# A change to a kernel

A Trainium2 kernel in raw Bass. Each change is traced through the code before it is run; then its result is given, and at the end why.

## The inputs

From the reference program:

~~~python
kernel_name = 'mk_xattn_seq_d1_seqx_r8_61e8bb'
~~~

The reference program's inputs, by name, type and shape:

~~~text
x: float32 [8, 256, 256]
ctx_2048: float32 [8, 1601, 256]
mask_BxS2_bf1: bool [8, 1601]
L0_xattn_ln1_w: float32 [256]
L0_xattn_ln1_b: float32 [256]
L0_xattn_q_w: float32 [256, 256]
L0_xattn_q_b: float32 [256]
L0_xattn_k_w: float32 [256, 256]
L0_xattn_k_b: float32 [256]
L0_xattn_v_w: float32 [256, 256]
L0_xattn_v_b: float32 [256]
L0_xattn_cproj_w: float32 [256, 256]
L0_xattn_cproj_b: float32 [256]
L0_xattn_ln2_w: float32 [256]
L0_xattn_ln2_b: float32 [256]
L0_xattn_fc_w: float32 [256, 1024]
L0_xattn_fc_b: float32 [1024]
L0_xattn_proj_w: float32 [1024, 256]
L0_xattn_proj_b: float32 [256]
~~~

## The kernel

This version passes the check below. Parts that the changes do not touch are left out, as marked.

~~~python
from contextlib import ExitStack
import numpy as np
import concourse.bass as bass
from concourse import mybir
F32 = mybir.dt.float32
F32R = mybir.dt.float32r
BF16 = mybir.dt.bfloat16
U8 = mybir.dt.uint8
I32 = mybir.dt.int32
ALU = mybir.AluOpType
ACT = mybir.ActivationFunctionType
AX = mybir.AxisListType
P = 128
B, LQ, LK, D = 8, 256, 1601, 256
H, HD = 16, 16
INNER = 4 * D
KC = D // P
TOK = B * LQ // P
QT = LQ // P
KT = -(-LK // P)
KP = KT * P
TAIL = LK - (KT - 1) * P
HG = 4
SLOTS = H // HG
HM = P // HD
VW = HD + 1
NT = [3, 3, 3, 4]
CH = len(NT)
T0 = [sum(NT[:c]) for c in range(CH)]
NK = [min(LK, (T0[c] + NT[c]) * P) - T0[c] * P for c in range(CH)]
NKE = [n + n % 2 for n in NK]
NKM = max(NKE)
CHUNK = [c for c in range(CH) for _ in range(NT[c])]
HALF = P // 2
NJ = HG // 2
MASKROW, MAXROW = 3 * HD, 3 * HD + 1
# ... lines 37 to 42 left out
NTG = B * LQ // TG
TT = TG // P
NI = INNER // P
QG = HG * LQ
PBUF = 4
# ... lines 48 to 53 stand in the diff
          15: (1, 0, 0), 17: (1, 0, 1), 21: (1, 1, 0), 23: (1, 1, 1)}
ROWS_AT = {5: (0, 2), 11: (0, 3), 19: (1, 0), 25: (1, 1)}
TURN_AT = {1: SLOTS - 1, 8: 0, 14: 1, 21: 2}
ATT_AT, CPROJ_AT, XT_AT, Q_AT = 2, 3, 4, 5
XSUMS_AT = {6 + i: 2 * QT + i for i in range(TOK - 2 * QT)}
YN_AT, YT_AT = 13, 16
STRADDLE = (7, 20)
HEAD_K = [(mt, c) for mt in range(2) for c in range(CH)]
HEAD_MAX = [(s, j) for s in range(2) for j in range(NJ)]
# ... lines 63 to 88 left out
def k_use(b, mt, c):
    return HEAD_K.index((mt, c)) if b == 0 else kb_use(b - 1, pair_of(K_AT, (mt, c)))
def v_use(b, kt):
    return HEAD_X.index(f"v{kt}") if b == 0 else xb_use(b - 1, pair_of(V_AT, kt))
# ... lines 93 to 100 left out
def build(nc, x, ctx_t, mask, w_kv, w_qc, fc, pj, cols, rows, ident, out):
    stack = ExitStack()
    with stack:
        def sb(name, shape, dt, where=stack):
            return where.enter_context(nc.sbuf_tensor(name, shape, dt))
        def sem(name):
            return stack.enter_context(nc.semaphore(name))
        k_scr = nc.dram_tensor("k_scr", [B, 2, 2, P, KP], F32).ap()
        v_scr = nc.dram_tensor("v_scr", [B, P, SLOTS, KT * HG * VW], F32).ap()
# ... lines 110 to 113 left out
        O = stack.enter_context(nc.psum_tensor("O", [P, 2, 512], F32))
        MB = stack.enter_context(nc.psum_tensor("MB", [P, 512], F32))
        XB = stack.enter_context(nc.psum_tensor("XB", [P, 512], F32))
        KB = O[:, 1, :]
        idn = sb("idn", [P, P], F32)
        hid = sb("hid", [P, TOK, D], F32)
        good = sb("good", [P, QT, HG], F32)
# ... lines 121 to 124 left out
        mv = sb("mv", [P, TOK, 2], F32)
        rs = sb("rs", [P, 4, TOK], F32)
        mv1 = sb("mv1", [P, TOK, 2], F32)
        rs1 = sb("rs1", [P, 4, TOK], F32)
        cols_s = sb("cols_s", [P, 20], F32)
        rows_s = sb("rows_s", [P, 3, D], F32)
        w_qc_s = sb("w_qc_s", [P, 2, KC, D], F32)
        some = sb("some", [P, B], F32)
# ... lines 133 to 139 stand in the diff
        ones = sb("ones", [2, LQ], F32)
        some_b = sb("some_b", [B, 2], F32)
        ln1_w, ln1_b, ln2_w, ln2_b = (cols_s[:, 2 * i:2 * i + 2] for i in range(4))
# ... lines 143 to 145 left out
        kst = sb("kst", [P, SLOTS, NJ, KP], F32R, mid)
        qst = sb("qst", [P, SLOTS, NJ, LQ], F32R, mid)
        kst_d, qst_d = kst[:].bitcast(F32), qst[:].bitcast(F32)
        mid.close()
        last = ExitStack()
# ... lines 151 to 156 left out
        vsl = sb("vsl", [P, 2, SLOTS, KT, HG * VW], F32)
        pr = sb("pr", [P, PBUF, QG], F32)
        w_raw = pr[:, 0, :].rearrange("p (a k d) -> p a k d", a=2, k=KC)
        mk_u = pr[0:B, 1, :].bitcast(U8)[:, 0:LK]
        mk_f = pr[0:B, 2:4, :].rearrange("p a n -> p (a n)")[:, 0:LK]
        early = ExitStack()
        w_hi = sb("w_hi", [P, 2, KC, D], F32R, early)
        w_lo = sb("w_lo", [P, 2, KC, D], F32R, early)
# ... lines 165 to 176 stand in the diff
        fc_hi = sb("fc_hi", [P, KC, INNER], F32R, late)
        fc_lo = sb("fc_lo", [P, KC, INNER], F32R, late)
        pj_hi = sb("pj_hi", [P, NI, D], F32R, late)
        pj_lo = sb("pj_lo", [P, NI, D], F32R, late)
        y_hi = sb("y_hi", [P, 2, KC, TG], F32R, late)
        y_lo = sb("y_lo", [P, 2, KC, TG], F32R, late)
        late.close()
        yn = fc_raw[:].rearrange("p k (a d) -> p (k a) d", d=D).rearrange("p (a t) d -> p a t d", a=2)
        yT = pj_raw[:].rearrange("p (a k u) d -> p a k (u d)", a=2, k=KC)
# ... lines 186 to 192 stand in the diff
        pads_set, w_split, mask_steps = map(sem, ("pads_set", "w_split", "mask_steps"))
        hi_done, lo_done, kh_done, qh_done, ql_done = map(sem, ("hi_done", "lo_done", "kh_done", "qh_done", "ql_done"))
        ln_steps, ln_root = sem("ln_steps"), sem("ln_root")
        good_steps, good_ready, flag_done = map(sem, ("good_steps", "good_ready", "flag_done"))
        xn_done, xb_done, xagain_done = map(sem, ("xn_done", "xb_done", "xagain_done"))
        o_zeroed, again_zeroed = sem("o_zeroed"), sem("again_zeroed")
        mlpw_hi, mlpw_lo = sem("mlpw_hi"), sem("mlpw_lo")
        kb_ready, kb_taken, mb_ready, mb_taken, xb_ready, xb_taken = map(
            sem, ("kb_ready", "kb_taken", "mb_ready", "mb_taken", "xb_ready", "xb_taken"))
        ONE = 1
        def section(name):
            s = Section()
            s.slot_in = [sem(f"{name}_slot_in{i}") for i in range(SLOTS)]
            s.mrow_in = [sem(f"{name}_mrow_in{i}") for i in range(SLOTS)]
            s.scores_done = sem(f"{name}_scores_done")
            s.exp_done = sem(f"{name}_exp_done")
            s.o_ready = sem(f"{name}_o_ready")
            s.o_taken = sem(f"{name}_o_taken")
            s.rec_done = sem(f"{name}_rec_done")
            s.h_steps = sem(f"{name}_h_steps")
            s.var_done = sem(f"{name}_var_done")
            s.root_done = sem(f"{name}_root_done")
            s.rstd_steps = sem(f"{name}_rstd_steps")
            s.yn_done = sem(f"{name}_yn_done")
            s.yt_ready = sem(f"{name}_yt_ready")
            s.yt_done = sem(f"{name}_yt_done")
            s.yhi_done = sem(f"{name}_yhi_done")
            s.ylo_done = sem(f"{name}_ylo_done")
            s.fc_ready = sem(f"{name}_fc_ready")
            s.g_done = sem(f"{name}_g_done")
            s.ghi_done = sem(f"{name}_ghi_done")
            s.glo_done = sem(f"{name}_glo_done")
            s.pj_ready = sem(f"{name}_pj_ready")
            s.ob_half = sem(f"{name}_ob_half")
            s.ob_done = sem(f"{name}_ob_done")
            s.out_done = [sem(f"{name}_out_done{i}") for i in range(2)]
            return s
        first = section("first")
        whole = section("whole")
        max_ready, max_taken, mx_done, x_ready, x_taken = map(
            sem, ("max_ready", "max_taken", "mx_done", "x_ready", "x_taken"))
        USES = HG * len(ALLKEYS) + 1
        XU = SLOTS + 2
        HEAD = TOK - QT
        XA_VAR = 4 * QT + 1
        XB0 = XA_VAR + 5
        XB_VAR = XB0 + 2 * (TOK - 2 * QT) + 1
        def failed(eng):
            eng.wait_ge(flag_done, 1)
            return eng.If(eng.value_load(flag[0:1, 0:1], min_val=0, max_val=1) < 1)
        block = stack.enter_context(nc.Block())
# ... lines 244 to 252 stand in the diff
                              ).then_inc(s_.slot_in[s], 16)
                eng.dma_start(kst_d[r0 + MASKROW:r0 + MASKROW + 1, s, :, 0:LK],
                              mask_scr[bass.ds(b, 1), :].unsqueeze(1).broadcast_to([1, NJ, LK])
                              ).then_inc(s_.slot_in[s], 16)
                for r, copies in ((0, 2), (1, 1)):
                    eng.dma_start(qst_d[r0 + 2 * HD * r:r0 + 2 * HD * r + copies * HD, s, :, :].rearrange("p j q -> p (j q)"),
                                  q_scr[bass.ds(b, 1), s // 2, r].rearrange("o (d h) q -> o d (h q)", h=HM)[
                                      :, :, h0 * LQ:(h0 + NJ) * LQ].broadcast_to([copies, HD, NJ * LQ])
# ... lines 261 to 276 stand in the diff
                    sp.dma_start(q_scr[b, mt].rearrange("r p q -> p r q"), qpart[:, mt, :, :].bitcast(F32)
                                 ).then_inc(q_out, 16)
            def send_rows(s_, b, s):
                for g_ in range(2):
                    r = g_ * HALF + MAXROW
                    sp.dma_start(qst_d[r:r + 1, s, :, :], mrow[NJ * g_:NJ * g_ + NJ, s % 2, :].bitcast(F32)
                                 ).then_inc(s_.mrow_in[s], 16)
# ... lines 284 to 302 stand in the diff
            load_ctx(sp, 0, 1)
            load_ctx(sp, 0, 2)
            sp.dma_start(w_qc_s[:], w_qc).then_inc(wqc_in, 16)
            load_ctx(sp, 0, 3)
            sp.dma_start(hid[:, 2 * QT:TOK, :], x[2 * QT:TOK].rearrange("n p d -> p n d")).then_inc(xrest_in, 16)
            sp.wait_ge(mask_steps, 4)
            sp.dma_start(some_scr.rearrange("o b -> b o"), some_b[:, 1:2]).then_inc(some_out, 16)
            sp.dma_start(mask_scr, mk_f).then_inc(mask_out, 16)
            sp.wait_ge(some_out, 16)
            sp.dma_start(some[:], some_scr[0].partition_broadcast(P)).then_inc(some_in, 16)
            sp.wait_ge(pads_set, 3)
            for r0 in (0, HALF):
                sp.dma_start(kst_d[r0 + MASKROW:r0 + MASKROW + 1, :, :, LK:KP].rearrange("p s j t -> p (s j) t"),
                             ones[0:1, 0:KP - LK].unsqueeze(1).broadcast_to([1, SLOTS * NJ, KP - LK])).then_inc(ones_in, 16)
                sp.dma_start(kst_d[r0 + MAXROW:r0 + MAXROW + 1, :, :, :].rearrange("p s j (n t) -> p (s j n) t", t=P),
                             ones[1:2, 0:P].unsqueeze(1).broadcast_to([1, SLOTS * NJ * KT, P])).then_inc(ones_in, 16)
                sp.dma_start(qst_d[r0 + MASKROW:r0 + MASKROW + 1, :, :, :].rearrange("p s j t -> p (s j) t"),
                             ones[1:2, 0:LQ].unsqueeze(1).broadcast_to([1, SLOTS * NJ, LQ])).then_inc(ones_in, 16)
# ... lines 321 to 342 stand in the diff
                first_rows(b, 2)
# ... lines 344 to 371 stand in the diff
                    sp.wait_ge(s_.ob_done, t + 1)
                    sp.dma_start(out[t * P:(t + 1) * P, :], ob[:, t % 2, :]).then_inc(s_.out_done[t % 2], 16)
                for i in range(2):
                    sp.wait_ge(s_.out_done[i], 16 * TOK // 2)
            store_out(first)
            with failed(sp):
                for s in range(SLOTS):
                    sp.sem_inc(whole.mrow_in[s], ONE)
                sp.wait_ge(v_out, 16 * B)
                sp.dma_start(hid[:], x.rearrange("n p d -> p n d")).then_inc(xagain_in, 16)
                with sp.Fori(0, B) as b:
                    sp.wait_ge(whole.h_steps, ONE + b)
                    for s in range(SLOTS):
                        fill(sp, whole, b, s)
                        sp.dma_start(vsl[:, 0, s, :, :].rearrange("p t w -> p (t w)"),
                                     v_scr[bass.ds(b, 1), :, s, :].rearrange("o p w -> (o p) w")).then_inc(whole.slot_in[s], 16)
                    for s in range(SLOTS):
                        sp.wait_ge(max_taken, ONE + USES * (SLOTS * b + s + 1))
                        send_rows(whole, b, s)
                store_out(whole)
        @block.gpsimd
        def _(pool):
            nc.gpsimd.memset(ones[:], 1.0).then_inc(pads_set, 1)
            pool.wait_ge(pads_set, 1)
            nc.gpsimd.memset(ones[0:1, :], -MASKED).then_inc(pads_set, 1)
# ... lines 397 to 403 stand in the diff
                nc.gpsimd.memset(vsl[64:TAIL, par, :, KT - 1, :], 1.0).then_inc(pads_set, 1)
                pool.wait_ge(pads_set, before + 3)
            def c_high(b, c):
# ... lines 407 to 409 left out
            def c_low(b, c):
                pool.wait_ge(hi_done, CH * b + c + 1)
                n = NKE[c]
                nc.gpsimd.tensor_tensor(c_lo[:, c, :, 0:n], cT[:, c, :, 0:n], c_hi[:, c, :, 0:n].bitcast(F32),
                                        ALU.subtract).then_inc(lo_done, 1)
            def x_bias(b):
                pool.wait_ge(xn_done, b + 1)
# ... lines 417 to 427 stand in the diff
                for c in range(CH):
                    pool.wait_ge(kb_ready, k_use(b - 1, 1, c) + 1)
                    pool.wait_ge(xb_ready, v_use(b - 1, T0[c] + NT[c] - 1) + 1)
                    c_high(b, c)
                    c_low(b, c)
                x_bias(b)
            pool.wait_ge(mlpw_in, 32)
            nc.gpsimd.tensor_copy(fc_hi[:], fc_raw[:]).then_inc(mlpw_hi, 1)
            nc.gpsimd.tensor_copy(pj_hi[:], pj_raw[:]).then_inc(mlpw_hi, 1)
            pool.wait_ge(mlpw_hi, 2)
            nc.gpsimd.tensor_tensor(fc_lo[:], fc_raw[:], fc_hi[:].bitcast(F32), ALU.subtract).then_inc(mlpw_lo, 1)
            nc.gpsimd.tensor_tensor(pj_lo[:], pj_raw[:], pj_hi[:].bitcast(F32), ALU.subtract).then_inc(mlpw_lo, 1)
            def y_low(s_):
                for c in range(NTG):
                    pool.wait_ge(s_.yhi_done, c + 1)
                    if c >= 2:
                        pool.wait_ge(s_.fc_ready, NI * (c - 1))
                    nc.gpsimd.tensor_tensor(y_lo[:, c % 2], yT[:, c % 2], y_hi[:, c % 2].bitcast(F32),
                                            ALU.subtract).then_inc(s_.ylo_done, 1)
            y_low(first)
            with failed(pool):
                pool.wait_ge(xagain_in, 16)
                nc.gpsimd.tensor_tensor(hid[:], hid[:], bc_s.unsqueeze(1).broadcast_to([P, TOK, D]), ALU.add
                                        ).then_inc(xagain_done, 1)
                y_low(whole)
        @block.scalar
        def _(act):
            act.dma_start(mk_u, mask).then_inc(mask_in, 16)
            act.dma_start(cols_s[:], cols).then_inc(cols_in, 16)
            act.dma_start(rows_s[:], rows.partition_broadcast(P)).then_inc(rows_in, 16)
            act.dma_start(idn[:], ident).then_inc(idn_in, 16)
            def high(c):
                act.wait_ge(ctx_in[c], 16)
                nc.scalar.activation(c_hi[:, c, :, 0:NKE[c]], cT[:, c, :, 0:NKE[c]], ACT.Copy).then_inc(hi_done, 1)
            def x_root(t0, t1, steps):
                act.wait_ge(ln_steps, steps)
                nc.scalar.activation(rs1[:, 1, t0:t1], rs1[:, 0, t0:t1], ACT.Sqrt).then_inc(ln_root, 1)
# ... lines 465 to 467 left out
            def exponential(s_, b, n):
                act.wait_ge(s_.scores_done, STEPS * b + n + 1)
                nc.scalar.activation(pr[:, n % PBUF, :], S[:, 2 * (n % 2):2 * (n % 2) + 2, :]
                                     .rearrange("p a n -> p (a n)"), ACT.Exp).then_inc(s_.exp_done, 1)
            def y_t(s_, c):
                for k in range(KC):
                    act.wait_ge(s_.yt_ready, KC * c + k + 1)
# ... lines 475 to 478 left out
            def gelus(s_):
                for c in range(NTG):
                    for i in range(NI):
# ... lines 482 to 485 left out
                        nc.scalar.activation(g[:, j % 2, :], S[:, j % 4, :], ACT.Gelu_apprx_tanh,
                                             bias=fcb_s[:, i:i + 1]).then_inc(s_.g_done, 1)
                        if i == 6 and c + 1 < NTG:
# ... lines 489 to 502 stand in the diff
                        h_root(first, 0, 0, HEAD)
                    if b == B - 1 and n == 2 * YT_AT + 4:
                        act.wait_ge(mlpw_lo, 2)
# ... lines 506 to 516 left out
        def _(dve):
            for s_ in (first, whole):
                dve.sem_inc(s_.h_steps, ONE)
            dve.sem_inc(max_taken, ONE)
            dve.sem_inc(x_taken, ONE)
            dve.sem_inc(whole.o_taken, ONE)
            dve.wait_ge(wkv_in, 16)
            nc.vector.tensor_copy(w_hi[:], w_raw).then_inc(w_split, 1)
# ... lines 525 to 532 stand in the diff
                nc.vector.tensor_scalar(mk_f, mk_f, some_b[:, 0:1], MASKED, ALU.subtract, ALU.mult).then_inc(mask_steps, 1)
                nc.vector.tensor_scalar(some_b[:, 1:2], some_b[:, 0:1], SCALE, None, ALU.mult).then_inc(mask_steps, 1)
            def newton(rs_, steps, before, root, roots):
                dve.wait_ge(root, roots)
                nc.vector.reciprocal(rs_[2], rs_[1]).then_inc(steps, 1)
                dve.wait_ge(steps, before + 1)
                nc.vector.tensor_tensor(rs_[3], rs_[0], rs_[2], ALU.mult).then_inc(steps, 1)
                dve.wait_ge(steps, before + 2)
                nc.vector.tensor_tensor(rs_[3], rs_[3], rs_[2], ALU.mult).then_inc(steps, 1)
                dve.wait_ge(steps, before + 3)
                nc.vector.tensor_scalar(rs_[3], rs_[3], -0.5, 1.5, ALU.mult, ALU.add).then_inc(steps, 1)
                dve.wait_ge(steps, before + 4)
                nc.vector.tensor_tensor(rs_[2], rs_[2], rs_[3], ALU.mult).then_inc(steps, 1)
                dve.wait_ge(steps, before + 5)
            def x_stats(n):
                nc.vector.bn_stats(st[:, n, :], hid[:, n, :]).then_inc(ln_steps, 1)
            def x_moments(t0, t1, steps):
                dve.wait_ge(ln_steps, steps)
                for n in range(t0, t1):
                    nc.vector.bn_aggr(mv1[:, n, :], st[:, n, :]).then_inc(ln_steps, 1)
                dve.wait_ge(ln_steps, steps + t1 - t0)
                nc.vector.tensor_scalar(rs1[:, 0, t0:t1], mv1[:, t0:t1, 1], EPS, None, ALU.add).then_inc(ln_steps, 1)
            def x_normalise(b):
                for q in range(QT):
                    n = QT * b + q
                    last = nc.vector.tensor_scalar(xn[:, q, :], hid[:, n, :], mv1[:, n, 0:1], rs1[:, 2, n:n + 1],
                                                   ALU.subtract, ALU.mult)
# ... lines 560 to 568 stand in the diff
                dve.wait_ge(kh_done, u + 1)
                nc.vector.scalar_tensor_tensor(out=kpart[:, i, 1, 0:n], in0=KB[:, 0:n], scalar=bk_s[:, mt:mt + 1],
                                               in1=kpart[:, i, 0, 0:n].bitcast(F32), op0=ALU.add, op1=ALU.subtract
                                               ).then_inc(kb_taken, 1)
            def v_evac(b, kt):
                m = TAIL if kt == KT - 1 else P
                if kt == 0:
                    dve.wait_ge(pads_set, 7 if b == 0 else 10)
                    if b >= 2:
                        dve.wait_ge(v_out, 16 * (b - 1))
                dve.wait_ge(xb_ready, v_use(b, kt) + 1)
                nc.vector.tensor_tensor(
                    vsl[0:m, b % 2, :, kt, :].rearrange("p s (h w) -> p s h w", w=VW)[:, :, :, 0:HD],
                    XB[0:m, 0:D].rearrange("p (s h d) -> p s h d", s=SLOTS, d=HD),
                    bv_s[0:m, :].rearrange("p (s h d) -> p s h d", s=SLOTS, d=HD), ALU.add).then_inc(xb_taken, 1)
            def xt_evac(use):
                dve.wait_ge(xb_ready, use + 1)
# ... lines 586 to 588 left out
                last.then_inc(xb_taken, 1)
            def q_evac(b, use):
                dve.wait_ge(some_in, 16)
                dve.wait_ge(xb_ready, use + 1)
# ... lines 593 to 595 left out
                last.then_inc(xb_taken, 1)
                if b > 0:
                    dve.wait_ge(q_out, 32 * b)
                dve.wait_ge(xb_taken, use + 1)
                nc.vector.tensor_copy(qpart[:, :, 0, :], qf[:]).then_inc(qh_done, 1)
# ... lines 601 to 603 left out
            def max_evac(s, j, kb, mb):
# ... lines 605 to 608 left out
                nc.vector.tensor_reduce(mx[:, s % 2, :, NJ + j], KB.rearrange("p (q k) -> p q k", q=QT), AX.X, ALU.max,
                                        negate=True).then_inc(kb_taken, 1)
            def rows_evac(b, s, mb):
                if b > 0 or s >= 2:
                    dve.wait_ge(first.mrow_in[(s + 2) % SLOTS], 32 * (b if s < 2 else b + 1))
                dve.wait_ge(mb_ready, mb + 1)
# ... lines 615 to 621 stand in the diff
                if s_ is first:
                    dve.wait_ge(good_steps, n + 1)
                    nc.vector.scalar_tensor_tensor(out=good[:], in0=ot[:, :, :, HD], scalar=LARGE, in1=good[:],
                                                   op0=ALU.is_lt, op1=ALU.mult).then_inc(good_steps, 1)
                dve.wait_ge(s_.rec_done, n + 1)
                return nc.vector.tensor_tensor(
                    att[:, :, s * HG * HD:(s + 1) * HG * HD].rearrange("p q (h d) -> p q h d", d=HD),
                    ot[:, :, :, 0:HD], rec[:].unsqueeze(3).broadcast_to([P, QT, HG, HD]), ALU.mult)
            def divide(b, s, use):
                dve.wait_ge(xb_ready, use + 1)
                quotient(first, SLOTS * b + s, s).then_inc(xb_taken, 1)
            def att_evac(use):
                dve.wait_ge(xb_ready, use + 1)
                nc.vector.tensor_copy(attT[:].rearrange("p k q -> p (k q)"), XB[:, :]).then_inc(xb_taken, 1)
# ... lines 636 to 640 left out
            def hidden(b, use):
                rows_ = slice(QT * b, QT * b + QT)
                dve.wait_ge(xb_done, b + 1)
                dve.wait_ge(xb_ready, use + 1)
                nc.vector.tensor_tensor(hid[:, rows_, :], XB[:, :].rearrange("p (q d) -> p q d", q=QT), hid[:, rows_, :],
                                        ALU.add).then_inc(xb_taken, 1)
                dve.wait_ge(xb_taken, use + 1)
                h_stats(first, b)
            def moments(s_, t0, t1, before):
                for n in range(t0, t1):
                    nc.vector.bn_aggr(mv[:, n, :], st[:, n, :]).then_inc(s_.rstd_steps, 1)
                dve.wait_ge(s_.rstd_steps, before + t1 - t0)
                nc.vector.tensor_scalar(rs[:, 0, t0:t1], mv[:, t0:t1, 1], EPS, None, ALU.add).then_inc(s_.var_done, 1)
            def rs_rows(r, t0, t1):
                return [r[:, i, t0:t1] for i in range(4)]
            def normalise(s_, t):
                if t >= 2:
                    dve.wait_ge(s_.yt_ready, KC * (t - 1))
# ... lines 659 to 662 left out
            def y_high(s_, c):
                dve.wait_ge(s_.yt_done, KC * (c + 1))
# ... lines 665 to 679 left out
            def checked():
                dve.wait_ge(good_steps, SLOTS * B + 1)
                nc.vector.tensor_reduce(good_p[:], good[:], AX.XY, ALU.min).then_inc(good_steps, 1)
                dve.wait_ge(good_ready, 1)
                nc.vector.tensor_reduce(good_all[:], MB[0:1, 0:P], AX.X, ALU.min).then_inc(good_steps, 1)
                dve.wait_ge(good_steps, SLOTS * B + 3)
                nc.vector.tensor_copy(flag[:], good_all[:]).then_inc(flag_done, 1)
            def mlp(s_):
                for c in range(NTG):
# ... lines 689 to 705 left out
                    for t in range(TT):
                        n = TT * c + t
                        dve.wait_ge(s_.pj_ready, n + 1)
                        if n >= 2:
                            dve.wait_ge(s_.out_done[n % 2], 16 * (n // 2))
                        nc.vector.tensor_tensor(ob[:, n % 2, :], O[:, n % 2, 0:D], pjb_s, ALU.add).then_inc(s_.ob_half, 1)
# ... lines 712 to 736 stand in the diff
            for c in range(CH):
                k_evac(0, 1, c)
                head(3 + c)
            head(7)
            max_evac(0, 0, len(HEAD_K), 0)
            head(8)
            max_evac(0, 1, len(HEAD_K) + 1, 1)
            head(9)
# ... lines 745 to 751 left out
            def units(b, p):
# ... lines 753 to 805 left out
            def all_maxima(n, s):
# ... lines 807 to 814 left out
                nc.vector.tensor_copy(mrow[:, s % 2, :], MB[0:HG, 0:LQ]).then_inc(max_taken, 1)
            with failed(dve):
                nc.vector.memset(O[:, 0, 0:LQ], 0.0).then_inc(again_zeroed, 1)
                dve.wait_ge(xagain_done, 1)
                with dve.Fori(0, B) as b:
                    for s in range(SLOTS):
# ... lines 821 to 827 stand in the diff
                    nc.vector.tensor_copy(attT[:].rearrange("p k q -> p (k q)"), XB[:, :]).then_inc(x_taken, 1)
                    dve.wait_ge(x_ready, XU * b + SLOTS + 2)
                    rows_ = bass.ds(QT * b, QT)
                    nc.vector.tensor_tensor(hid[:, rows_, :], XB[:, :].rearrange("p (q d) -> p q d", q=QT), hid[:, rows_, :],
                                            ALU.add).then_inc(x_taken, 1)
                    dve.wait_ge(x_taken, ONE + XU * (b + 1))
                    h_stats(whole, b)
                dve.wait_ge(whole.h_steps, ONE + B)
# ... lines 836 to 841 left out
        def _(pe):
# ... lines 843 to 850 left out
            def k_unit(b, mt, c):
                n, cut = NKE[c], slice(mt * P, (mt + 1) * P)
                if mt == 0:
                    pe.wait_ge(lo_done, CH * b + c + 1)
                bank_free(kb_taken, k_use(b, mt, c))
                product3(KB[:, 0:n], [(w_hi[:, 0, k, cut], w_lo[:, 0, k, cut]) for k in range(KC)],
                         [(c_hi[:, c, k, 0:n], c_lo[:, c, k, 0:n]) for k in range(KC)]).then_inc(kb_ready, 1)
            def v_unit(b, kt):
                c, m = CHUNK[kt], TAIL if kt == KT - 1 else P
                cut = slice((kt - T0[c]) * P, (kt - T0[c]) * P + m)
                pe.wait_ge(lo_done, CH * b + c + 1)
                bank_free(xb_taken, v_use(b, kt))
                product3(XB[0:m, 0:D], [(c_hi[:, c, k, cut], c_lo[:, c, k, cut]) for k in range(KC)],
                         [(w_hi[:, 1, k, :], w_lo[:, 1, k, :]) for k in range(KC)]).then_inc(xb_ready, 1)
# ... lines 865 to 914 left out
            def scores(b, n):
                s, kt = divmod(n, KT)
                if kt == 0:
                    pe.wait_ge(first.mrow_in[s], 32 * (b + 1))
                if STEPS * b + n >= 2:
                    pe.wait_ge(first.exp_done, STEPS * b + n - 1)
                score_products(s, kt, n).then_inc(first.scores_done, 1)
            def values(b, n):
                s, kt = divmod(n, KT)
                if n == 0:
                    pe.wait_ge(xb_taken, v_use(b, KT - 1) + 1)
                if kt == 0 and SLOTS * b + s > 0:
                    pe.wait_ge(first.o_taken, SLOTS * b + s)
                pe.wait_ge(first.exp_done, STEPS * b + n + 1)
                last = value_products(b % 2, s, kt, n)
                if kt == KT - 1:
# ... lines 931 to 937 stand in the diff
                    for q in range(QT):
                        last = nc.tensor.transpose(XB[:, k * LQ + q * P:k * LQ + (q + 1) * P],
                                                   att[:, q, k * P:(k + 1) * P], idn[:])
                return last
            def cproj_products():
                for q in range(QT):
                    for k in range(KC):
                        last = nc.tensor.matmul(XB[:, q * D:(q + 1) * D], attT[:, k, q * P:(q + 1) * P],
                                                w_qc_s[:, 1, k, :], start=k == 0, stop=k == KC - 1)
                return last
            def turn_o(b, s, use):
                pe.wait_ge(first.o_taken, SLOTS * b + s + 1)
# ... lines 950 to 957 left out
            def turn_y(s_, t):
                for i in range(TT):
                    pe.wait_ge(s_.yn_done, TT * t + i + 1)
                    for k in range(KC):
                        if t >= 1 and i == 0:
                            pe.wait_ge(s_.yt_done, KC * (t - 1) + k + 1)
# ... lines 964 to 967 left out
            def ending(i):
# ... lines 969 to 976 left out
                elif i == 4:
                    pe.wait_ge(xb_taken, XB_END + 3)
            def mlp(s_):
                for c in range(NTG):
                    pe.wait_ge(s_.ylo_done, c + 1)
                    for i in range(NI):
# ... lines 983 to 986 left out
                        product3(S[:, j % 4, :], [(fc_hi[:, k, cut], fc_lo[:, k, cut]) for k in range(KC)],
                                 [(y_hi[:, c % 2, k, :], y_lo[:, c % 2, k, :]) for k in range(KC)]).then_inc(s_.fc_ready, 1)
# ... lines 989 to 992 left out
                        if s_ is first and c == 1 and i == 7:
                            pe.wait_ge(first.yt_done, KC * (c + 2))
                            pe.wait_ge(good_steps, SLOTS * B + 2)
                            nc.tensor.matmul(MB[0:1, 0:P], good_p[:], idn[:], start=True, stop=True).then_inc(good_ready, 1)
                    for t in range(TT):
                        n = TT * c + t
                        if s_ is first and n < 2:
                            pe.wait_ge(first.o_taken, SLOTS * B)
# ... lines 1001 to 1010 left out
                        last.then_inc(s_.pj_ready, 1)
            pe.sem_inc(whole.exp_done, ONE)
# ... lines 1013 to 1039 left out
            pe.wait_ge(o_zeroed, 1)
            def units(b, p):
# ... lines 1042 to 1046 left out
                if p in TURN_AT and (b > 0 or p > 1):
                    if b == B - 1 and p > YT_AT:
                        pe.wait_ge(first.yt_done, KC)
# ... lines 1050 to 1063 left out
                if b == B - 1 and p == YT_AT:
                    pe.wait_ge(mb_taken, MB_END)
                    pe.wait_ge(xb_taken, xb_use(b, p))
                    turn_y(first, 0)
            for b in range(B):
                for p in range(PAIRS):
                    for n in (2 * p, 2 * p + 1):
                        scores(b, n)
                    before = [(b, n - 2) if n >= 2 else (b - 1, STEPS + n - 2) for n in (2 * p, 2 * p + 1)]
# ... lines 1073 to 1083 left out
            def all_maxima(n, b, s):
                pe.wait_ge(whole.slot_in[s], 16 * (FILLS + 1) * (b + 1))
                for h in range(HG):
                    g_, j = h // NJ, h % NJ
# ... lines 1088 to 1095 left out
            with failed(pe):
                pe.wait_ge(again_zeroed, 1)
                with pe.Fori(0, B) as b:
                    for s in range(SLOTS):
                        all_maxima(SLOTS * b + s, b, s)
                        pe.wait_ge(whole.mrow_in[s], ONE + 32 * (b + 1))
                        for kt in range(KT):
                            n = KT * s + kt
                            pe.wait_ge(whole.exp_done, STEPS * b + n + ONE)
                            score_products(s, kt, n).then_inc(whole.scores_done, 1)
                            pe.wait_ge(whole.exp_done, STEPS * b + n + 1 + ONE)
# ... lines 1107 to 1152 left out
~~~

## The check

Each version is built for the chip and then run in the instruction-level simulator with its race detector on. The run must end, and the outputs must be finite and agree with the reference within bounds. A version can fail by a data race, a semaphore race, a deadlock, NaN or inf, wrong values, a read of memory that it has not written, or a refusal by the build. The simulator fills memory that was never written with NaN and refuses most reads of bytes that still belong to an earlier tile.

## Change 1, to the kernel above

~~~diff
--- before.py
+++ after.py
@@ -48,6 +48,8 @@
 STEPS = SLOTS * KT
 PAIRS = STEPS // 2
 SAMPLE = 256
+KBUF = 4
+CTX_AT = [24, 28, 32, 36]
 K_AT = {0: (0, 0), 2: (0, 1), 4: (0, 2), 6: (0, 3), 8: (1, 0), 10: (1, 1), 12: (1, 2), 14: (1, 3)}
 V_AT = {0: 0, 6: 1, 7: 2, 9: 3, 10: 4, 11: 5, 12: 6, 13: 7, 15: 8, 16: 9, 17: 10, 18: 11, 19: 12}
 MAX_AT = {1: (0, 2, 0), 3: (0, 2, 1), 7: (0, 3, 0), 9: (0, 3, 1),
@@ -133,7 +135,7 @@
         mx = sb("mx", [P, 2, QT, HG], F32)
         mxp = sb("mxp", [P, QT, HG, 4], F32)
         mrow = sb("mrow", [HG, 2, LQ], F32R)
-        osb = sb("osb", [P, 2, LQ], F32)
+        osb = sb("osb", [P, LQ], F32)
         rec = sb("rec", [P, QT, HG], F32)
         att = sb("att", [P, QT, D], F32)
         attT = sb("attT", [P, KC, LQ], F32)
@@ -165,12 +167,11 @@
         c_hi = sb("c_hi", [P, CH, KC, NKM], F32R, early)
         cT = sb("cT", [P, CH, KC, NKM], F32, early)
         c_lo = sb("c_lo", [P, CH, KC, NKM], F32R, early)
-        kpart = sb("kpart", [P, 2, 2, NKM], F32R, early)
-        qf = sb("qf", [P, 2, LQ], F32, early)
+        kpart = sb("kpart", [P, KBUF, 2, NKM], F32R, early)
         qpart = sb("qpart", [P, 2, 2, LQ], F32R, early)
         xn = sb("xn", [P, QT, D], F32, early)
-        xT = sb("xT", [P, KC, LQ], F32, early)
         early.close()
+        qf, xT = xn, attT
         late = ExitStack()
         fc_raw = sb("fc_raw", [P, KC, INNER], F32, late)
         pj_raw = sb("pj_raw", [P, NI, D], F32, late)
@@ -186,7 +187,7 @@
         cols_in, rows_in, wkv_in, wqc_in, idn_in, x_in, xrest_in, mask_in = map(
             sem, ("cols_in", "rows_in", "wkv_in", "wqc_in", "idn_in", "x_in", "xrest_in", "mask_in"))
         ctx_in = [sem(f"ctx_in{c}") for c in range(CH)]
-        k_out = [sem(f"k_out{i}") for i in range(2)]
+        k_out = [sem(f"k_out{i}") for i in range(KBUF)]
         v_out, q_out = sem("v_out"), sem("q_out")
         mask_out, some_out, some_in, ones_in, mlpw_in, xagain_in = map(
             sem, ("mask_out", "some_out", "some_in", "ones_in", "mlpw_in", "xagain_in"))
@@ -244,9 +245,9 @@
         def load_ctx(eng, b, c):
             eng.dma_start(cT[:, c, :, 0:NK[c]], ctx_t[b, :, :, T0[c] * P:T0[c] * P + NK[c]].rearrange("k p t -> p k t")
                           ).then_inc(ctx_in[c], 16)
-        def fill(eng, s_, b, s):
+        def fill(eng, s_, b, s, halves=range(2)):
             rows_of = k_scr[bass.ds(b, 1), s // 2].rearrange("o r (d h) t -> (o r d) h t", h=HM)
-            for g_ in range(2):
+            for g_ in halves:
                 r0, h0 = g_ * HALF, HG * (s % 2) + NJ * g_
                 eng.dma_start(kst_d[r0:r0 + 2 * HD, s, :, 0:LK], rows_of[:, h0:h0 + NJ, 0:LK]).then_inc(s_.slot_in[s], 16)
                 eng.dma_start(kst_d[r0 + 2 * HD:r0 + 3 * HD, s, :, 0:LK], rows_of[0:HD, h0:h0 + NJ, 0:LK]
@@ -261,16 +262,25 @@
                                   ).then_inc(s_.slot_in[s], 16)
         FILLS = 10
         def k_landed(eng, units):
-            eng.wait_ge(k_out[0], 16 * ((units + 1) // 2))
-            eng.wait_ge(k_out[1], 16 * (units // 2))
+            for i in range(KBUF):
+                eng.wait_ge(k_out[i], 16 * ((units + KBUF - 1 - i) // KBUF))
         UK = 2 * CH
+        def first_fill(eng, b, s, halves=range(2)):
+            eng.wait_ge(q_out, 32 * (b + 1))
+            k_landed(eng, UK * b + CH * (s // 2 + 1))
+            if b == 0:
+                eng.wait_ge(mask_out, 16)
+                eng.wait_ge(ones_in, 16 * 6)
+            else:
+                eng.wait_ge(first.scores_done, STEPS * (b - 1) + KT * (s + 1))
+            fill(eng, first, b, s, halves)
         @block.sync
         def _(sp):
             def store_k(b, mt, c):
                 u, t, n = UK * b + CH * mt + c, T0[c] * P, NK[c]
                 sp.wait_ge(kb_taken, k_use(b, mt, c) + 1)
                 sp.dma_start(k_scr[b, mt, :, :, t:t + n].rearrange("r p t -> p r t"),
-                             kpart[:, u % 2, :, 0:n].bitcast(F32)).then_inc(k_out[u % 2], 16)
+                             kpart[:, u % KBUF, :, 0:n].bitcast(F32)).then_inc(k_out[u % KBUF], 16)
             def store_q(b):
                 sp.wait_ge(ql_done, b + 1)
                 for mt in range(2):
@@ -284,19 +294,6 @@
             def first_rows(b, s):
                 sp.wait_ge(mb_taken, rows_use(b, s) + 1)
                 send_rows(first, b, s)
-            def first_fill(b, s):
-                sp.wait_ge(q_out, 32 * (b + 1))
-                k_landed(sp, UK * b + CH * (s // 2 + 1))
-                if b > 0:
-                    sp.wait_ge(first.scores_done, STEPS * (b - 1) + KT * (s + 1))
-                fill(sp, first, b, s)
-            def next_ctx(b, c):
-                if b < B:
-                    sp.wait_ge(lo_done, CH * (b - 1) + c + 1)
-                    load_ctx(sp, b, c)
-            def store_v(b):
-                sp.wait_ge(xb_taken, v_use(b, KT - 1) + 1)
-                sp.dma_start(v_scr[b], vsl[:, b % 2].rearrange("p s t w -> p s (t w)")).then_inc(v_out, 16)
             sp.dma_start(w_raw, w_kv).then_inc(wkv_in, 16)
             load_ctx(sp, 0, 0)
             sp.dma_start(hid[:, 0:2 * QT, :], x[0:2 * QT].rearrange("n p d -> p n d")).then_inc(x_in, 16)
@@ -321,22 +318,13 @@
             for c in range(CH):
                 store_k(0, 0, c)
             store_q(0)
-            sp.wait_ge(mask_out, 16)
-            sp.wait_ge(ones_in, 16 * 6)
-            first_fill(0, 0)
-            first_fill(0, 1)
+            first_fill(sp, 0, 0, [0])
             for c in range(CH):
                 store_k(0, 1, c)
-            first_fill(0, 2)
-            next_ctx(1, 0)
-            next_ctx(1, 1)
             first_rows(0, 0)
-            next_ctx(1, 2)
             first_rows(0, 1)
-            next_ctx(1, 3)
-            store_v(0)
             for b in range(B):
-                first_fill(b, 3)
+                first_fill(sp, b, 3)
                 if b + 1 < B:
                     for c in range(3):
                         store_k(b + 1, 0, c)
@@ -344,28 +332,16 @@
                 if b + 1 < B:
                     store_q(b + 1)
                     store_k(b + 1, 0, 3)
-                    first_fill(b + 1, 0)
+                    first_fill(sp, b + 1, 0)
                     store_k(b + 1, 1, 0)
-                    next_ctx(b + 2, 0)
                     store_k(b + 1, 1, 1)
-                    next_ctx(b + 2, 1)
                 first_rows(b, 3)
                 if b + 1 < B:
                     store_k(b + 1, 1, 2)
-                    first_fill(b + 1, 1)
+                    first_fill(sp, b + 1, 1)
                     store_k(b + 1, 1, 3)
-                    next_ctx(b + 2, 2)
                     first_rows(b + 1, 0)
-                    next_ctx(b + 2, 3)
-                    first_fill(b + 1, 2)
-                    store_v(b + 1)
-                if b + 2 == B:
-                    k_landed(sp, UK * B)
-                    sp.wait_ge(q_out, 32 * B)
-                    sp.wait_ge(xb_taken, v_use(B - 1, KT - 1) + 1)
-                    sp.dma_start(fc_raw[:], fc).then_inc(mlpw_in, 16)
-                    sp.dma_start(pj_raw[:], pj).then_inc(mlpw_in, 16)
-                if b + 1 < B:
+                    first_fill(sp, b + 1, 2)
                     first_rows(b + 1, 1)
             def store_out(s_):
                 for t in range(TOK):
@@ -397,7 +373,8 @@
             nc.gpsimd.memset(kst_d[:, :, :, LK:KP], 0.0).then_inc(pads_set, 1)
             nc.gpsimd.memset(cT[:, CH - 1, :, NK[-1]:NKM], 0.0).then_inc(pads_set, 1)
             def v_pads(par, before):
-                nc.gpsimd.memset(vsl[:, par], 1.0).then_inc(pads_set, 1)
+                pool.wait_ge(pads_set, before)
+                nc.gpsimd.memset(vsl[:, par].rearrange("p s t (h w) -> p (s t h) w", w=VW)[:, :, HD], 1.0).then_inc(pads_set, 1)
                 pool.wait_ge(pads_set, before + 1)
                 nc.gpsimd.memset(vsl[64:P, par, :, KT - 1, :], 0.0).then_inc(pads_set, 1)
                 pool.wait_ge(pads_set, before + 2)
@@ -417,11 +394,10 @@
                 rows_ = slice(QT * b, QT * b + QT)
                 nc.gpsimd.tensor_tensor(hid[:, rows_, :], hid[:, rows_, :], bc_s.unsqueeze(1).broadcast_to([P, QT, D]),
                                         ALU.add).then_inc(xb_done, 1)
-            c_low(0, 0)
             v_pads(0, 4)
-            for c in range(1, CH):
+            v_pads(1, 7)
+            for c in range(CH):
                 c_low(0, c)
-            v_pads(1, 7)
             pool.wait_ge(rows_in, 16)
             x_bias(0)
             for b in range(1, B):
@@ -489,14 +465,42 @@
                             y_t(s_, c + 1)
                     if c == 0 and s_ is first:
                         h_root(first, 1, HEAD, TOK)
+            def next_ctx(b, c):
+                act.wait_ge(lo_done, CH * (b - 1) + c + 1)
+                load_ctx(act, b, c)
+            def store_v(b):
+                act.wait_ge(xb_taken, v_use(b, KT - 1) + 1)
+                act.dma_start(v_scr[b], vsl[:, b % 2].rearrange("p s t w -> p s (t w)")).then_inc(v_out, 16)
+            def load_mlp():
+                k_landed(act, UK * B)
+                act.wait_ge(q_out, 32 * B)
+                act.wait_ge(xb_taken, v_use(B - 1, KT - 1) + 1)
+                act.dma_start(fc_raw[:], fc).then_inc(mlpw_in, 16)
+                act.dma_start(pj_raw[:], pj).then_inc(mlpw_in, 16)
             act.wait_ge(cols_in, 16)
             act.wait_ge(pads_set, 4)
+            act.wait_ge(mask_in, 16)
+            nc.scalar.activation(mk_f, mk_u, ACT.Copy).then_inc(mask_steps, 1)
             high(0)
+            high(1)
             x_root(0, 2 * QT, XA_VAR)
-            for c in range(1, CH):
+            for c in range(2, CH):
                 high(c)
+            for c in range(CH):
+                next_ctx(1, c)
+            first_fill(act, 0, 0, [1])
+            first_fill(act, 0, 1)
+            first_fill(act, 0, 2)
             for b in range(B):
                 for n in range(STEPS):
+                    if n == 10 and b == 0:
+                        store_v(0)
+                    if n in CTX_AT and b + 2 < B:
+                        next_ctx(b + 2, CTX_AT.index(n))
+                    if n == 48 and b + 1 < B:
+                        store_v(b + 1)
+                    if n == 44 and b + 2 == B:
+                        load_mlp()
                     if b == 0 and n == 40:
                         x_root(2 * QT, TOK, XB_VAR)
                     if b == B - 1 and n == 20:
@@ -525,8 +529,6 @@
             dve.wait_ge(w_split, 1)
             nc.vector.tensor_tensor(w_lo[:], w_raw, w_hi[:].bitcast(F32), ALU.subtract).then_inc(w_split, 1)
             def mask_rows():
-                dve.wait_ge(mask_in, 16)
-                nc.vector.tensor_copy(mk_f, mk_u).then_inc(mask_steps, 1)
                 dve.wait_ge(mask_steps, 1)
                 nc.vector.tensor_reduce(some_b[:, 0:1], mk_f, AX.X, ALU.max).then_inc(mask_steps, 1)
                 dve.wait_ge(mask_steps, 2)
@@ -560,9 +562,9 @@
                 last.then_inc(xn_done, 1)
             def k_evac(b, mt, c):
                 u, n = UK * b + CH * mt + c, NK[c]
-                i, use = u % 2, k_use(b, mt, c)
-                if u >= 2:
-                    dve.wait_ge(k_out[i], 16 * (u // 2))
+                i, use = u % KBUF, k_use(b, mt, c)
+                if u >= KBUF:
+                    dve.wait_ge(k_out[i], 16 * (u // KBUF))
                 dve.wait_ge(kb_ready, use + 1)
                 nc.vector.tensor_scalar(kpart[:, i, 0, 0:n], KB[:, 0:n], bk_s[:, mt:mt + 1], None, ALU.add
                                         ).then_inc(kh_done, 1)
@@ -615,7 +617,7 @@
                 nc.vector.tensor_copy(mrow[:, s % 2, :], MB[0:HG, 0:LQ]).then_inc(mb_taken, 1)
             def take_o(b, s):
                 dve.wait_ge(first.o_ready, SLOTS * b + s + 1)
-                nc.vector.tensor_copy(osb[:, s % 2, :], O[:, 0, 0:LQ]).then_inc(first.o_taken, 1)
+                nc.vector.tensor_copy(osb[:], O[:, 0, 0:LQ]).then_inc(first.o_taken, 1)
             def quotient(s_, n, s):
                 ot = XB[:, 0:QT * P].rearrange("p (q h w) -> p q h w", q=QT, w=32)
                 nc.vector.reciprocal(rec[:], ot[:, :, :, HD]).then_inc(s_.rec_done, 1)
@@ -712,25 +714,25 @@
                         dve.wait_ge(s_.ob_half, n + 1)
                         nc.vector.tensor_tensor(ob[:, n % 2, :], ob[:, n % 2, :], hid[:, n, :], ALU.add
                                                 ).then_inc(s_.ob_done, 1)
+            def head(kt):
+                v_evac(0, kt)
+            mask_rows()
+            nc.vector.memset(good[:], 1.0).then_inc(good_steps, 1)
+            nc.vector.memset(O[:, 0, 0:LQ], 0.0).then_inc(o_zeroed, 1)
             dve.wait_ge(x_in, 16)
             for n in range(2 * QT):
                 x_stats(n)
             x_moments(0, 2 * QT, 2 * QT)
-            nc.vector.memset(good[:], 1.0).then_inc(good_steps, 1)
-            nc.vector.memset(O[:, 0, 0:LQ], 0.0).then_inc(o_zeroed, 1)
             dve.wait_ge(cols_in, 16)
             dve.wait_ge(rows_in, 16)
-            newton(rs_rows(rs1, 0, 2 * QT), ln_steps, XA_VAR, ln_root, 1)
-            x_normalise(0)
-            mask_rows()
-            def head(kt):
-                v_evac(0, kt)
             k_evac(0, 0, 0)
             head(0)
             k_evac(0, 0, 1)
             head(1)
+            newton(rs_rows(rs1, 0, 2 * QT), ln_steps, XA_VAR, ln_root, 1)
             k_evac(0, 0, 2)
             head(2)
+            x_normalise(0)
             k_evac(0, 0, 3)
             xt_evac(HEAD_X.index("xt"))
             q_evac(0, HEAD_X.index("q"))
@@ -821,7 +823,7 @@
                         n = SLOTS * b + s
                         all_maxima(n, s)
                         dve.wait_ge(whole.o_ready, n + 1)
-                        nc.vector.tensor_copy(osb[:, s % 2, :], O[:, 0, 0:LQ]).then_inc(whole.o_taken, 1)
+                        nc.vector.tensor_copy(osb[:], O[:, 0, 0:LQ]).then_inc(whole.o_taken, 1)
                         dve.wait_ge(x_ready, XU * b + s + 1)
                         quotient(whole, n, s).then_inc(x_taken, 1)
                     dve.wait_ge(x_ready, XU * b + SLOTS + 1)
@@ -931,7 +933,7 @@
                     last.then_inc(first.o_ready, 1)
             def turn_products(s):
                 for q in range(QT):
-                    last = nc.tensor.transpose(XB[:, q * P:(q + 1) * P], osb[:, s % 2, q * P:(q + 1) * P], idn[:])
+                    last = nc.tensor.transpose(XB[:, q * P:(q + 1) * P], osb[:, q * P:(q + 1) * P], idn[:])
                 return last
             def att_products():
                 for k in range(KC):
~~~

### Trace

1. Hunks in order.
- Constants `KBUF = 4` and `CTX_AT`.
- `osb` becomes `[P, LQ]`. `kpart` goes from 2 to 4 slots. `qf` and `xT` become names for `xn` and `attT`.
- `k_out` has 4 semaphores. `fill` takes `halves`, and `k_landed` and `first_fill` are shared.
- `store_k` uses `u % KBUF`. SP loses `next_ctx`, `store_v`, the MLP load and part of the batch-0 fills.
- Pool: `v_pads` sets only column HD to 1.0, waits `before`, and both calls precede `c_low`.
- ACT gains the mask cast, `high(1)` earlier, context loads, fills, `store_v` and `load_mlp`.
- DVE: `mask_rows` moves first and loses the cast; `k_evac` uses 4 slots; `newton` and `x_normalise(0)` move later; `take_o` and PE `turn_products` use the one `osb`.

2. Space. `NK` = 384, 384, 384, 449, so `NKM` = 450.
- Early: w_hi and w_lo 8192, c_hi, cT and c_lo 43200, kpart 4·2·450·4 = 14400, qpart 4096, xn 2048: 71936 bytes, against 68832 before. Net growth with `osb` is 2080.
- Visible others: hid 16384, kst 53248, qst 8192, vsl 28288, pr 16384, and about 17 KB of small tensors (idn 512, rows_s 3072, w_qc_s 4096, mrow 2048, osb 1024, att and attT 4096, ones 1024, statistics and flags about 1.5 KB).
- Sum: 71936 + 122496 + about 17400 = about 211.8 KB. The Trainium skill's SBUF page leaves about 208 KiB = 212992 bytes. About 1.1 KB remains. Lines 121-124 and 151-156 are left out, so the total is close but fits on what is printed.

3. Does the late region still land on dead bytes? Late is 6·8192 + 16384 = 65536, below 71936, and covers w through most of `kpart`. `load_mlp` waits `k_landed(act, UK * B)` and the last V `xb_taken`, so PE has finished with w and c, and all kpart stores have landed. qpart and xn now lie past 65536. Nothing live is overwritten.

4. `k_out` with four slots. u=0..3 need no wait; u=4 waits `k_out[0]` ≥ 16; u=63 (i=3) waits 16·15 = 240, after 15 earlier stores. `k_landed(4)` gives (7-i)//4 = 1 for each i; `k_landed(8)` gives 2; `k_landed(64)` gives 16. Can partial counts of two stores mix? Store u+4 follows `kb_taken`, which follows DVE's wait for store u. One store per semaphore is in flight, so the count is sound.

5. One `osb`: can `take_o(s+1)` overwrite it under the transposes of s? Slot 0's values end at n=12, done in pair 7; its turn is pair 8; slot 1's values end in pair 13. `divide` has `dve.wait_ge(xb_ready, use + 1)`, which PE raises after the transposes, and DVE passes it before the next `take_o`. In the second pass `dve.wait_ge(x_ready, XU * b + s + 1)` stands between the copies. Ordered.

6. `qf = xn`, both [P,2,256] F32. `q_evac` writes after `xb_ready` for q, later on PE than the xn transposes and gated by the xT evacuation, so the old reads are over. The next `x_normalise` call and the low-part subtract (601-603) are left out. On the printed lines the DVE queue runs them in order, with q of a batch taken at pair 5 and DVE's waits for its own later increments, such as `kh_done` in `k_evac`, before the next `x_normalise`.

7. `xT = attT`. In batch b: att at pair 2, cproj at 3, xt at 4, q at 5. `xt_evac` waits `xb_ready` for xt, which PE issues after cproj has read attT. The next `att_evac` waits for a count past q. Both directions are held by XB's use order.

8. `v_pads`. `(s t h)` has strides 884, 68, 17 with counts 4, 13, 4, which merge, giving 208 elements per partition. Are all bytes written before `store_v` reads? Columns 0..15 come from `v_evac` for rows 0..m-1. In the tail, m = 65, rows 64..127 are zeroed and `vsl[64:TAIL]` set to 1.0. Rows 65..127 are therefore zero, row 64 gets its values later, and nothing is unwritten. Counts stay 4→7→10, and DVE waits 7 or 10.

9. Mask cast on ACT. ACT waits `mask_in` 16, writes mk_f and raises `mask_steps` to 1; DVE waits 1, then 2, then reaches 4. Only ACT can supply the first count. The Trainium skill does not say that ACT refuses uint8 input; Copy runs on ACT and the bytes are SBUF on both sides. Exponentials later overwrite pr, but `first_fill(act, 0, ...)` has waited `mask_out`, so the DMA's read is finished.

10. Start-up deadlock? ACT does mask, high(0), high(1), x_root (`ln_steps` 4+4+1 = 9), high(2), high(3), then `next_ctx(1, c)`. DVE reaches 9 after `mask_rows`, whose input ACT produced first. SP has issued all context loads before its `mask_steps` wait. Pool's `c_low(0, c)` needs only ACT's highs. `newton` now follows v1, and `x_normalise(0)` follows v2 and precedes the xt evacuation. PE's head is left out (1013-1039); xt cannot take XB before v2 is evacuated, so `xn_done` arrives in time if it is waited for at xt.

11. Fills in batch 0. Slot 0 gets 5·16 from SP and 5·16 from ACT: 160 = 16·FILLS. ACT's `first_fill(act, 0, 2)` needs k units 4..7, stored by SP after its own half fill; DVE takes those in the head without any exponential. SP's `first_rows(0, 0)` follows those stores. No cycle. Batch 1 refills from SP wait `scores_done`, which PE raises after using the slot.

12. ACT waits inside the loop.
- n=24..36: `next_ctx(b + 2, c)` waits `lo_done` CH·(b+1)+c+1. Pool reaches it after batch b+1's context, loaded a batch earlier, and batch b's K and V, finished by pair 19 of batch b-1. It also proves that cT has been read.
- n=44, b=6: K (1,3) is at pair 14 and V 12 at pair 19, needing scores up to 39; SP's store follows `first_fill(7, 1)`, needing 26 scores. Exponentials up to 43 are issued. No block.
- n=48: `store_v(b + 1)` needs pair 19. `store_v(0)` at n=10 needs the head only.

13. `v_out`: `v_evac(2, 0)` waits 16 while store 1 may have been issued. The Trainium skill's DMA page warns of two DMAs in flight sharing a semaphore. Before the change store 0 and store 1 had this same wait with no `v_out` wait between them, both on SP; now both are on ACT. The exposure is unaltered: store 0 goes at n=10, store 1 at n=48, and the wait is in the next batch. It remains a small doubt, not something the change introduces.

14. The second pass: SP waits `v_out` 16·B, and its last `first_fill` waited `k_landed` for all 64 units and `q_out` 256. The removed waits on SP are thus covered for `fill(sp, whole, ...)`.

15. Weighing. No printed line gives a certain fault. The remaining doubts are the space margin, uint8 on ACT, the shared `v_out`, and the left-out placement of `x_normalise` and the head. The riskiest new access is the single `osb`, closed by `dve.wait_ge(xb_ready, use + 1)` in `divide`. The forecast is a pass.

Verdict before the run: it passes the check (chance of passing: 80 in 100).

### Result

The version failed with a semaphore race.

~~~text
SemaphoreRace: The program ends on core 0 but no engine of the core is ordered after these semaphore increments. Wait for each on core 0 before the program ends (a plain Pool drain also waits for Pool's own DMAs):
  semaphore $116 v_out: Activation (I-2214) (incremented it to 128)
~~~

## Trying a fix

The message says that no engine is ordered after the increment that brings `v_out` to 128. Each `store_v` adds 16, so 128 is the eighth, `store_v(B - 1)`, which Activation issues at `n == 48` of batch 6. `v_evac` waits for at most 16·(7-1) = 96. The only wait for 16·B stands under `with failed(sp):`, so a run whose flag is good skips it; step 14 takes it as unconditional cover. The change set this off by moving `store_v` from SP to Activation. On SP, output stores that `store_out` waits for followed it on the same queue; on Activation `load_mlp` comes earlier, at `n == 44`, and no later DMA is printed. A repair can supply an unconditional wait for 128. Lifting SP's existing line above the branch serves both paths and delays no engine's compute work.

~~~diff
--- before.py
+++ after.py
@@ -351,8 +351,8 @@
                     sp.wait_ge(s_.out_done[i], 16 * TOK // 2)
             store_out(first)
+            sp.wait_ge(v_out, 16 * B)
             with failed(sp):
                 for s in range(SLOTS):
                     sp.sem_inc(whole.mrow_in[s], ONE)
-                sp.wait_ge(v_out, 16 * B)
                 sp.dma_start(hid[:], x.rearrange("n p d -> p n d")).then_inc(xagain_in, 16)
                 with sp.Fori(0, B) as b:
~~~

SP now reaches its end only after `v_out` is 128, on either path, and the second pass still reads `v_scr` after that wait. All eight stores are issued without needing anything SP does after `store_out(first)`, so the wait cannot block. The sum is exact, 8·16, and no space changes. The message lists no other semaphore. What remains is a fault that this end-of-program report could have hidden, such as wrong values. Chance of passing: 88 in 100.

The patched version passed the check.

The run confirms that SP's wait for 16·B on both paths removes the semaphore race, and that this race hid no second fault that the check reports; the patched version was not run on a chip. The patch cures the fault and gives up no part of the change: the context loads from batch 1 on, the V stores and the loads of the MLP weights stay on Activation. No other printed place needs the same mend.

## Why change 1 failed

The deciding rule is the message's own: every DMA's increment needs an engine ordered after it before the program ends.

What protected the last V store before the change was likely queue order on SP. The Trainium skill's DMA page says that an increment lands after every earlier write of the same DMA engine, which covers the case if both DMAs use all 16. On a chip only the fallback reads `v_scr`, and there the wait already stood.

The trace in hindsight. Step 14 stopped short: "SP waits `v_out` 16·B" is true of the second pass, but the step never asked who waits when that pass is skipped. It did not call the wait unconditional, as the text before the patch has it.

Step 13 had `v_out` in hand and noted that "now both are on ACT", yet closed with "The exposure is unaltered". That holds for two stores sharing a count, but not for the end of the program. Following DVE's waits to their last value, and looking for a later ACT DMA that some engine waits for, would have shown the gap. Step 15's "No printed line gives a certain fault" therefore does not hold.

Step 14 covered the removed `k_out` and `q_out` waits properly, and the byte sums of step 2 recount correctly for the tensors it itemises. The patched version leaves the shared count of step 13 as it was; no run shown reported it.

To carry over. When a DMA moves to another engine's queue, find on every branch a wait that covers its last increment before the program ends. A wait inside a conditional does not serve the other path, and later waited DMAs on the old queue no longer cover it.
